# Expert dispatch in 256-row packs of one expert each, with paired row loads and the region padding moved to the sync queue

A Trainium2 kernel in raw Bass, reviewed for correctness before it was run.

## The reference

~~~python
import numpy as np
import jax
import jax.numpy as jnp
def _softmax(x, axis=-1):
    return jax.nn.softmax(x, axis=axis)
def _gelu(x):
    return jax.nn.gelu(x, approximate=True)
def _silu(x):
    return jax.nn.silu(x)
def _sigmoid(x):
    return jax.nn.sigmoid(x)
def _layernorm(x, axis=-1, eps=1e-05):
    m = jnp.mean(x, axis=axis, keepdims=True)
    v = jnp.var(x, axis=axis, keepdims=True)
    return (x - m) / jnp.sqrt(v + eps)
def _scatter_add(tgt, idx, src, axis=0):
    return tgt.at[idx].add(src)
def _segment_sum(src, seg, n):
    return jax.ops.segment_sum(src, seg, n)
kernel_name = 'mk_adj_ffn_d1_adj_r2_ceec9e'
def setup_inputs(seed: int=0):
    np.random.seed(seed)
    _w = jnp.asarray
    def _rec_inputs():
        import jax
        import jax.numpy as jnp
        _gk = jax.random.key(seed)
        x = -0.0005207 + 1.001 * jax.random.normal(jax.random.fold_in(_gk, 1), (8192, 128), jnp.float32)
        _a = jax.random.bernoulli(jax.random.fold_in(_gk, 2), 0.00195312, (8192, 8192))
        _a = jnp.logical_or(_a, jnp.swapaxes(_a, -1, -2))
        _a = jnp.logical_or(_a, jnp.eye(8192, dtype=bool))
        _af = _a.astype(jnp.float32)
        _af = _af * jax.random.uniform(jax.random.fold_in(_gk, 3), (8192, 8192), jnp.float32, 0.05, 2.05)
        adj = _af
        return (x, adj)
    x, adj = _rec_inputs()
    def _L0_gnn_setup():
        import jax, jax.numpy as jnp
        import numpy as np
        N = 4096
        D = 128
        CUTOFF = 1.0
        MU = 1.0
        SIGMA = 0.5
        def sensitivity(r, mu, sigma):
            return jnp.exp(-(1.0 / r - 1.0 / mu) ** 2 / (2.0 * sigma * sigma))
        key = jax.random.key(seed)
        k_z, k_d, k_w = jax.random.split(key, 3)
        z = jax.random.normal(k_z, (N, D), dtype=jnp.float32)
        dist_matrix = jax.random.uniform(k_d, (N, N), dtype=jnp.float32) * 2.0 + 0.05
        W = jax.random.normal(k_w, (D, D), dtype=jnp.float32)
        B = jnp.zeros((D,), dtype=jnp.float32)
        return {'z': z, 'dist_matrix': dist_matrix, 'W': W, 'B': B}
    _L0_gnn_all = _L0_gnn_setup()
    _L0_gnn_in = {k: v for k, v in _L0_gnn_all.items() if k in ('W', 'B')}
    del _L0_gnn_all
    def _L0_ffn_setup():
        import jax, jax.numpy as jnp
        import numpy as np
        B, S, H, F, E, K = (8, 2048, 128, 256, 16, 2)
        EPS = 1e-05
        key = jax.random.key(seed)
        ks = jax.random.split(key, 9)
        sc = 0.02
        return {'x': jax.random.normal(ks[0], (B, S, H), dtype=jnp.float32), 'gate_w': jax.random.normal(ks[1], (H, E), dtype=jnp.float32) * sc, 'gate_b': jnp.zeros((E,), dtype=jnp.float32), 'w1': jax.random.normal(ks[2], (E, H, F), dtype=jnp.float32) * sc, 'b1': jnp.zeros((E, F), dtype=jnp.float32), 'w2': jax.random.normal(ks[3], (E, F, H), dtype=jnp.float32) * sc, 'b2': jnp.zeros((E, H), dtype=jnp.float32), 'gamma': jnp.ones((H,), dtype=jnp.float32), 'beta': jnp.zeros((H,), dtype=jnp.float32)}
    _L0_ffn_all = _L0_ffn_setup()
    _L0_ffn_in = {k: v for k, v in _L0_ffn_all.items() if k in ('gate_w', 'gate_b', 'w1', 'b1', 'w2', 'b2', 'gamma', 'beta')}
    del _L0_ffn_all
    return {'x': x, 'adj': adj, 'L0_gnn_W': _L0_gnn_in['W'], 'L0_gnn_B': _L0_gnn_in['B'], 'L0_ffn_gate_w': _L0_ffn_in['gate_w'], 'L0_ffn_gate_b': _L0_ffn_in['gate_b'], 'L0_ffn_w1': _L0_ffn_in['w1'], 'L0_ffn_b1': _L0_ffn_in['b1'], 'L0_ffn_w2': _L0_ffn_in['w2'], 'L0_ffn_b2': _L0_ffn_in['b2'], 'L0_ffn_gamma': _L0_ffn_in['gamma'], 'L0_ffn_beta': _L0_ffn_in['beta']}
def reference(x, adj, L0_gnn_W, L0_gnn_B, L0_ffn_gate_w, L0_ffn_gate_b, L0_ffn_w1, L0_ffn_b1, L0_ffn_w2, L0_ffn_b2, L0_ffn_gamma, L0_ffn_beta):
    import jax
    import jax.numpy as jnp
    def _L0_gnn_ref(z, dist_matrix, W, B):
        import jax, jax.numpy as jnp
        import numpy as np
        N = 4096
        D = 128
        CUTOFF = 1.0
        MU = 1.0
        SIGMA = 0.5
        def sensitivity(r, mu, sigma):
            return jnp.exp(-(1.0 / r - 1.0 / mu) ** 2 / (2.0 * sigma * sigma))
        msg = z @ W + B
        sens = sensitivity(dist_matrix, MU, SIGMA)
        weights = jnp.where(dist_matrix < CUTOFF, sens, 0.0)
        return weights @ msg
    def _L0_ffn_ref(x, gate_w, gate_b, w1, b1, w2, b2, gamma, beta):
        import jax, jax.numpy as jnp
        import numpy as np
        B, S, H, F, E, K = (8, 2048, 128, 256, 16, 2)
        EPS = 1e-05
        gate_logits = x @ gate_w + gate_b
        topk_vals, topk_idx = jax.lax.top_k(gate_logits, K)
        topk_w = jax.nn.softmax(topk_vals, axis=-1)
        h = jax.nn.relu(jnp.einsum('bsh,ehf->bsef', x, w1) + b1)
        expert_out = jnp.einsum('bsef,efh->bseh', h, w2) + b2
        sel = jnp.take_along_axis(expert_out, topk_idx[:, :, :, None], axis=2)
        moe = jnp.sum(topk_w[..., None] * sel, axis=2)
        y = x + moe
        mu = jnp.mean(y, axis=-1, keepdims=True)
        var = jnp.var(y, axis=-1, keepdims=True)
        return (y - mu) / jnp.sqrt(var + EPS) * gamma + beta
    x = x + _L0_gnn_ref(_layernorm(x, axis=-1), adj, L0_gnn_W, L0_gnn_B)
    x = x + _L0_ffn_ref(_layernorm(x, axis=-1)[None], L0_ffn_gate_w, L0_ffn_gate_b, L0_ffn_w1, L0_ffn_b1, L0_ffn_w2, L0_ffn_b2, L0_ffn_gamma, L0_ffn_beta)[0]
    return x
_drawn_inputs = setup_inputs
def setup_inputs(seed=0):
    import zlib
    import numpy as np
    out = dict(_drawn_inputs(seed))
    spreads = {'L0_gnn_B': (0.0, 0.335),
     'L0_ffn_gate_b': (0.0, 0.8),
     'L0_ffn_b1': (0.0, 2.0),
     'L0_ffn_b2': (0.0, 2.0),
     'L0_ffn_gamma': (1.0, 0.6),
     'L0_ffn_beta': (0.0, 0.8)}
    factors = {'L0_ffn_gate_w': 8.0, 'L0_ffn_w1': 8.0, 'L0_ffn_w2': 8.0}
    for name, (base, spread) in spreads.items():
        noise = np.random.default_rng([zlib.crc32(name.encode()), seed]).standard_normal(out[name].shape)
        drawn = base * np.exp(spread * noise) if base else spread * noise
        out[name] = jnp.asarray(drawn.astype(out[name].dtype))
    for name, factor in factors.items():
        out[name] = (out[name] * factor).astype(out[name].dtype)
    return out
~~~

## The kernel before

This version passed the check below.

Parts that the change does not touch are left out, as marked.

~~~python
import concourse.bass as bass
from concourse import mybir
from contextlib import ExitStack
F32 = mybir.dt.float32
I32 = mybir.dt.int32
U32 = mybir.dt.uint32
ALU = mybir.AluOpType
ACT = mybir.ActivationFunctionType
AX = mybir.AxisListType
P = 128
EPS = 1e-5
TINY = 1e-18
def gnn_moe_kernel(nc, x, adj, gnn_w, gnn_b, gate_w, gate_b, w1, b1, w2, b2, gamma, beta, out):
    N, D = x.shape
    E, _, F = w1.shape
    FT = F // P
    K = 2
    TB = 4
    ROWS = TB * P
    GROUPS = N // ROWS
    JC = 512
    CHUNKS = N // JC
    RING = 8
    PAIRS = JC // (2 * P)
    PPG = CHUNKS * PAIRS
    WSLOTS = 2
    SQUARE_LEAD, LOG_LEAD, MASK_LEAD = 2, 4, 6
    assert PAIRS == 2 and CHUNKS % RING == 0 and RING % 2 == 0
    REGION = N + P
    TILES = K * N // P + E
    SPARE = E * REGION
    U = 4
    assert TILES % U == 0
    adj_v = adj.rearrange("(g b p) j -> p g b j", b=TB, p=P)
    out_v = out.rearrange("(g b p) d -> p g b d", b=TB, p=P)
    x_v = x.rearrange("(t p) d -> p t d", p=P)
    H = U // 2
    TURNS = TILES // U
    rows_in = nc.dram_tensor("rows_in", [SPARE + E * P, D], F32).ap()
    rows_out = nc.dram_tensor("rows_out", [TILES * P, D], F32).ap()
    results_v = rows_out.rearrange("(n u p) d -> p n u d", u=H, p=P)
    ctx = ExitStack()
    with ctx:
        def sb(name, shape, dt=F32):
            return ctx.enter_context(nc.sbuf_tensor(name, shape, dt))
        def sem(name):
            return ctx.enter_context(nc.semaphore(name))
        chunk = sb("chunk", [P, RING, TB, JC])
        wT = sb("wT", [P, WSLOTS, 2 * ROWS])
# ... lines 50 to 58 left out
        gb_bc = sb("gb_bc", [P, E])
        gamma_bc = sb("gamma_bc", [P, D])
        beta_bc = sb("beta_bc", [P, D])
        ident = sb("ident", [P, P])
        ones = sb("ones", [P, P])
        before = sb("before", [P, P])
        tiny = sb("tiny", [P, 1])
        minus2 = sb("minus2", [P, 1])
        eps = sb("eps", [P, 1])
        zeros = sb("zeros", [P, D])
        pool_carrier = sb("pool_carrier", [1, 3])
        carrier = sb("carrier", [1, 2])
        iota_e = sb("iota_e", [P, E])
        region0 = sb("region0", [P, E])
        y = sb("y", [P, TB, D])
        yT = sb("yT", [P, ROWS])
        accT = yT
        stats = sb("stats", [P, TB, 6])
        mv = sb("mv", [P, N // P, 2])
# ... lines 78 to 93 left out
        picked = sb("picked", [P, K, TB, E])
        rowf = sb("rowf", [P, K, TB])
        row_now = sb("row_now", [P, K, TB], I32)
        row_all = sb("row_all", [P, GROUPS, K * TB])
        nexts = sb("nexts", [P, E])
        ends = sb("ends", [1, E], I32)
        count = sb("count", [P, E])
        tiles_of = sb("tiles_of", [P, E])
        tiles_to = [sb(f"tiles_to{i}", [P, E]) for i in range(2)]
        steps128 = sb("steps128", [P, N // P])
        tile_no = sb("tile_no", [1, TILES])
        mv_now = sb("mv_now", [P, 2, TB, 2])
        w_tab = sb("w_tab", [1, H + TILES + U], I32)
        r_tab = sb("r_tab", [1, TILES], I32)
        ring = chunk[:, :, :, :].rearrange("p r b j -> p (r b j)")
        rin = ring[:, 0:U * D].rearrange("p (u d) -> p u d", u=U)
        rT = ring[:, 512:512 + U * P].rearrange("p (u d) -> p u d", u=U)
        hs = ring[:, 1024:1024 + U * F].rearrange("p (u f) -> p u f", u=U)
        hT = ring[:, 2048:2048 + U * F].rearrange("p (u f) -> p u f", u=U)
        ro = ring[:, 3072:3072 + U * D].rearrange("p (u d) -> p u d", u=U)
        back = [ring[:, 4096 + i * 1024:5120 + i * 1024].rearrange("p (k d) -> p k d", k=K * TB) for i in range(2)]
        zs = [ring[:, i:i + ROWS].rearrange("p (b d) -> p b d", b=TB) for i in (6144, 8192)]
        fin = [ring[:, 6656 + i * ROWS:6656 + (i + 1) * ROWS].rearrange("p (b d) -> p b d", b=TB) for i in range(2)]
        row_back = [ring[:, 7680 + i * K * TB:7680 + (i + 1) * K * TB].bitcast(I32) for i in range(2)]
        moved = ring[:, 13312:13312 + GROUPS * K * TB * (E - 1)].rearrange("p (r e) -> p r e", e=E - 1)
        move = ring[:, 15360:15360 + GROUPS * K * TB]
        many = ring[0:1, 8192:8192 + TILES * E].rearrange("p (t e) -> p t e", e=E)
        tile_e = ring[0:1, 11264:11264 + TILES]
        tile_s = ring[0:1, 11456:11456 + TILES]
        over = ring[:, 12288:12288 + E * (N // P)].rearrange("p (e k) -> p e k", e=E)
        tp = [ctx.enter_context(nc.psum_tensor(f"tp{i}", [P, 2 * ROWS], F32)) for i in range(2)]
        acc = ctx.enter_context(nc.psum_tensor("acc", [P, ROWS], F32))
        sp_ = [ctx.enter_context(nc.psum_tensor(f"spare{i}", [P, ROWS], F32)) for i in range(2)]
        misc = ctx.enter_context(nc.psum_tensor("misc", [P, ROWS], F32))
        bank_x = [tp[0][:, 0:ROWS], tp[1][:, 0:ROWS], acc[:, :], sp_[0][:, :]]
        bank_y = [tp[0][:, ROWS:2 * ROWS], tp[1][:, ROWS:2 * ROWS], misc[:, :], sp_[1][:, :]]
        loaded = [sem(f"chunk_loaded{i}") for i in range(RING)]
        weights_in = sem("weights_in")
        x_in = sem("x_in")
# ... lines 133 to 140 left out
        blank = sem("blank")
        zeros_ok = sem("zeros_ok")
        const_ok = sem("const_ok")
        vec = sem("vector_step")
# ... lines 145 to 155 left out
        diff_ready = sem("diff_ready")
        exp_ready = sem("exp_ready")
        rows_ready = sem("rows_ready")
        carried = sem("carried")
        scattered = sem("scattered")
        y_free = sem("y_free")
        table_ready = sem("table_ready")
        spare_zero = sem("spare_zero")
        padded = sem("padded")
        all_in = sem("all_in")
        rin_full = [sem(f"rin_full{u}") for u in range(U)]
        rin_turned = sem("rin_turned")
        rT_ready = sem("rT_ready")
        hid_full = sem("hid_full")
        hs_ready = sem("hs_ready")
        hid_turned = sem("hid_turned")
        hT_ready = sem("hT_ready")
        o_full = sem("o_full")
        ro_ready = sem("ro_ready")
        ro_out = [sem(f"ro_out{h}") for h in range(2)]
# ... lines 176 to 181 left out
        W_DMAS = 9
        POOL_CONSTS = 8
        CONSTS = POOL_CONSTS + 4
        MISC = 4
        SETUP_MISC = 2
        def row(t):
            return t.rearrange("(a d) -> a d", a=1).partition_broadcast(P)
        def tile_experts(n, engine):
            _, values = nc.values_load_multi_w_load_instructions(
                w_tab[0:1, bass.ds(n * U, H + U)], engines=[engine], min_val=0, max_val=E - 1)
            return values
        def rows(t, g):
            return t[:, bass.ds(g * TB, TB), :] if len(t.shape) == 3 else t[:, bass.ds(g * TB, TB)]
        @block.sync
        def _(sp):
            sp.dma_start(xs[:, :, :], x_v).then_inc(x_in, 16)
            def load(g, c):
                sp.dma_start(chunk[:, c % RING, :, :],
                             adj_v[:, g, :, c * JC:(c + 1) * JC]).then_inc(loaded[c % RING], 16)
            sp.dma_start(wgs[:, :], gnn_w).then_inc(x_in, 16)
            sp.dma_start(bg_bc[:, :], row(gnn_b)).then_inc(x_in, 16)
            for c in range(RING):
                load(0, c)
            for dst, src in ((gws[:, :], gate_w),
# ... lines 206 to 212 left out
                             (beta_bc[:, :], row(beta))):
                sp.dma_start(dst, src).then_inc(weights_in, 16)
            def group(g, last):
                for c in range(CHUNKS):
                    if last and c + RING >= CHUNKS:
                        break
                    sp.wait_ge(turned, (g * CHUNKS + c + 1) * PAIRS)
                    n = c + RING
                    load(g + n // CHUNKS, n % CHUNKS)
            with sp.Fori(0, GROUPS - 1) as g:
                group(g, False)
            group(GROUPS - 1, True)
            sp.wait_ge(table_ready, 1)
            sp.wait_ge(all_in, 1)
            with sp.Fori(0, TILES // U) as n:
                for u in range(U):
                    r = sp.value_load(r_tab[0:1, bass.ds(n * U + u, 1)], min_val=0, max_val=SPARE + (E - 1) * P)
                    sp.wait_ge(rin_turned, n * U + u + 1)
                    sp.dma_start(rin[:, u, :], rows_in[bass.ds(r, P), :]).then_inc(rin_full[u], 16)
            sp.sem_inc(fin_free, 2)
            with sp.Fori(0, GROUPS // 2) as n:
                for i in range(2):
                    sp.wait_ge(fin_ready, 2 * n + i + 1)
                    sp.dma_start(out_v[:, 2 * n + i, :, :], fin[i]).then_inc(stored[i], 16)
                for i in range(2):
                    sp.wait_ge(stored[i], (n + 1) * 16)
                    sp.sem_inc(fin_free, 1)
            for i in range(2):
                sp.wait_ge(stored[i], GROUPS // 2 * 16)
        @block.gpsimd
        def _(pool):
            pool.memset(ident[:, :], 0.0).then_inc(blank, 1)
            pool.memset(before[:, :], 1.0).then_inc(blank, 1)
            pool.memset(ones[:, :], 1.0).then_inc(const_ok, 1)
            pool.memset(tiny[:, :], TINY).then_inc(const_ok, 1)
            pool.memset(zeros[:, :], 0.0).then_inc(zeros_ok, 1)
            pool.memset(pool_carrier[:, :], 0.0).then_inc(zeros_ok, 1)
            pool.iota(iota_e[:, :], pattern=[[1, E]], base=0, channel_multiplier=0,
                      allow_small_or_imprecise_dtypes=True).then_inc(const_ok, 1)
            pool.iota(region0[:, :], pattern=[[REGION, E]], base=0, channel_multiplier=0,
                      allow_small_or_imprecise_dtypes=True).then_inc(const_ok, 1)
            pool.iota(steps128[:, :], pattern=[[P, N // P]], base=0, channel_multiplier=0,
                      allow_small_or_imprecise_dtypes=True).then_inc(const_ok, 1)
            pool.iota(tile_no[:, :], pattern=[[1, TILES]], base=0, channel_multiplier=0,
                      allow_small_or_imprecise_dtypes=True).then_inc(const_ok, 1)
            pool.wait_ge(blank, 2)
            pool.affine_select(out=ident[:, :], in_=ident[:, :], compare_op=ALU.not_equal, fill=1.0,
                               base=0, pattern=[[-1, P]], channel_multiplier=1).then_inc(const_ok, 1)
            pool.affine_select(out=before[:, :], in_=before[:, :], compare_op=ALU.is_gt, fill=0.0,
                               base=0, pattern=[[1, P]], channel_multiplier=-1).then_inc(const_ok, 1)
            pool.wait_ge(zeros_ok, 2)
            for e in range(E):
                pool.dma_start(rows_in[SPARE + e * P:SPARE + (e + 1) * P, :], zeros[:, :]).then_inc(spare_zero, 16)
            def carry():
                pool.tensor_tensor(pool_carrier[0:1, 0:1], pool_carrier[0:1, 1:2], pool_carrier[0:1, 2:3],
                                   ALU.mult).then_inc(carried, 1)
            pool.sem_inc(y_free, 1)
            pool.sem_inc(carried, 1)
            with pool.Fori(0, GROUPS) as g:
                pool.wait_ge(carried, g + 1)
                pool.wait_ge(rows_ready, g + 1)
                carry()
                for k in range(K):
                    for b in range(TB):
                        pool.indirect_dma_start(
                            rows_in, bass.IndirectOffsetOnAxis(row_now[:, k, b:b + 1].bitcast(U32), 0),
                            y[:, b, :], None).then_inc(scattered, 16)
                pool.wait_ge(scattered, (g + 1) * K * TB * 16)
                pool.sem_inc(y_free, 1)
            pool.wait_ge(table_ready, 1)
            with pool.Fori(0, E) as e:
                end = pool.value_load(ends[0:1, bass.ds(e, 1)], min_val=0, max_val=SPARE - P)
                pool.dma_start(rows_in[bass.ds(end, P), :], zeros[:, :]).then_inc(padded, 16)
            pool.wait_ge(padded, E * 16)
            pool.wait_ge(spare_zero, E * 16)
            pool.sem_inc(all_in, 1)
            with pool.Fori(0, TURNS) as n:
                for h in range(2):
                    pool.wait_ge(ro_ready, n * U + (h + 1) * H)
                    pool.dma_start(results_v[:, bass.ds(2 * n + h, 1), :, :].rearrange("p a u d -> p (a u) d"),
                                   ro[:, h * H:(h + 1) * H, :]).then_inc(ro_out[h], 16)
            with pool.Fori(0, GROUPS // 2) as n:
                for i in range(2):
                    pool.wait_ge(carried, GROUPS + 2 * n + i + 1)
                    pool.wait_ge(idx_ready, 2 * n + i + 1)
                    carry()
                    for kb in range(K * TB):
                        pool.indirect_dma_start(
                            back[i][:, kb, :], None, rows_out,
                            bass.IndirectOffsetOnAxis(row_back[i][:, kb:kb + 1].bitcast(U32), 0)).then_inc(back_in[i], 16)
        @block.scalar
        def _(act):
            act.preload_act_table_set("natural_log_exp_and_others")
            act.sem_inc(weighted, 2)
            act.wait_ge(const_ok, CONSTS)
            def two(c):
# ... lines 309 to 342 left out
            invert(0, 0)
            with act.Fori(0, GROUPS) as g:
                guess(g, 0)
            log(0, 2)
            invert(0, 2)
            group(0, False, False)
            with act.Fori(1, GROUPS - 1) as g:
                group(g, True, False)
            group(GROUPS - 1, True, True)
            for m in range(PPG):
                gate_slot(GROUPS - 1, m)
            def copy_rows(n, h):
                for i in range(H):
                    u = (h % 2) * H + i
                    act.wait_ge(rin_turned, U + n * U + h * H + i + 1)
                    act.activation(rT[:, u, :], bank_x[u][:, 0:P], ACT.Copy).then_inc(rT_ready, 1)
            def relu_hidden(n, h):
# ... lines 360 to 369 left out
            copy_rows(0, 0)
            with act.Fori(0, TURNS - 1) as n:
                step(n, False)
            step(TURNS - 1, True)
            def first_norm(g, i, first=False):
                if not first:
# ... lines 376 to 389 left out
            guess(2 * GROUPS, 0)
            with act.Fori(0, GROUPS // 2 - 1) as n:
                for i in range(2):
                    second_norm(2 * n + i, i)
# ... lines 394 to 399 left out
        def _(dve):
            steps = [0]
            def plain_next():
                dve.tensor_copy(carrier[0:1, 1:2], carrier[0:1, 0:1])
            def link(ins, base, plain=False):
                steps[0] += 1
                ins.then_inc(vec, 1)
# ... lines 407 to 411 left out
            def mask(g, c):
                dve.wait_ge(loaded[c % RING], (g * (CHUNKS // RING) + c // RING + 1) * 16)
                dve.scalar_tensor_tensor(out=slot(c), in0=slot(c), scalar=1.0, in1=slot(c),
                                         op0=ALU.is_lt, op1=ALU.mult).then_inc(masked, 1)
            def square(g, c):
                dve.wait_ge(inverted, g * (CHUNKS // 2) + c // 2 + 1)
                dve.scalar_tensor_tensor(out=slot(c), in0=slot(c), scalar=2.0, in1=slot(c),
                                         op0=ALU.subtract, op1=ALU.mult).then_inc(squared, 1)
            def rows_stats(src, i, base):
                plain_next()
                for b in range(TB):
                    ins = dve.bn_stats(stats[:, b, :], src[:, b, :])
                link(ins, base, plain=True)
                for b in range(TB):
                    ins = dve.bn_aggr(mv_now[:, i, b, :], stats[:, b, :])
# ... lines 427 to 434 left out
            def normalise(src, dst):
# ... lines 436 to 438 left out
                ins.then_inc(ln_ready, 1)
            dve.memset(w_tab[:, :], 0).then_inc(const_ok, 1)
            dve.memset(minus2[:, :], -2.0).then_inc(const_ok, 1)
            dve.memset(eps[:, :], EPS).then_inc(const_ok, 1)
            dve.memset(carrier[:, :], 0.0).then_inc(const_ok, 1)
            dve.wait_ge(const_ok, CONSTS)
            for c in range(3):
                mask(0, c)
            dve.sem_inc(misc_read, 1)
            dve.wait_ge(x_in, 3 * 16)
            NORM_STEPS = 5
            def keep_group(g, more):
# ... lines 451 to 459 left out
                dve.tensor_tensor(rows(msg, g), misc[:, :].rearrange("p (b d) -> p b d", b=TB),
                                  bg_bc[:, :].unsqueeze(1).to_broadcast([P, TB, D]), ALU.add).then_inc(misc_read, 1)
            rows_stats(rows(xs, 0), 0, 0)
            refine(0, 0, 0)
            normalise(rows(xs, 0), y)
            with dve.Fori(0, GROUPS - 1) as g:
                keep_group(g, True)
            keep_group(GROUPS - 1, False)
# ... lines 468 to 472 left out
            SETUP_ALL = GROUPS * NORM_STEPS
            GATE_STEPS = 11
            dve.tensor_copy(nexts[:, :], region0[:, :]).then_inc(vec, 1)
            dve.wait_ge(vec, SETUP_ALL + 1)
            def spread(t, shape):
                return t.to_broadcast(shape)
            def gate_sum(g):
                dve.wait_ge(added, (g + 1) * PPG + WSLOTS)
# ... lines 481 to 486 left out
            def gate_slot(g, m):
# ... lines 488 to 491 left out
                if m == 2:
                    steps[0] = 0
                    dve.wait_ge(misc_full, results + 1)
                    dve.tensor_tensor(rows(xs, g), misc[:, :].rearrange("p (b d) -> p b d", b=TB),
                                      rows(xs, g), ALU.add).then_inc(misc_read, 1)
                if m == 3:
                    dve.wait_ge(misc_read, 1 + results + 1)
                    rows_stats(rows(xs, g), 0, base)
                if m == 6:
                    refine(GROUPS + g, 0, base)
                    dve.wait_ge(y_free, g + 1)
                    normalise(rows(xs, g), y)
                    dve.tensor_copy(rows(mv, g), mv_now[:, 0, :, :])
# ... lines 505 to 508 left out
                if m == 11:
                    dve.wait_ge(misc_full, results + 3)
                    dve.tensor_tensor(logits[:, :, :], misc[:, 0:TB * E].rearrange("p (b e) -> p b e", b=TB),
                                      gb_bc[:, :].unsqueeze(1).to_broadcast([P, TB, E]), ALU.add).then_inc(misc_read, 1)
                if m == 12:
                    dve.wait_ge(misc_read, 1 + results + 3)
# ... lines 515 to 524 left out
                if m == 14:
                    need()
                    dve.tensor_tensor(dv[:, :], top8[:, :, 1], top8[:, :, 0], ALU.subtract).then_inc(diff_ready, 1)
                    done(dve.tensor_copy(idxf[:, :, :], idx8[:, :, 0:K]))
                if m == 15:
                    need()
                    for k in range(K):
                        ins = dve.tensor_tensor(hot[:, k, :, :], iota_e[:, :].unsqueeze(1).to_broadcast([P, TB, E]),
                                                idxf[:, :, k:k + 1].to_broadcast([P, TB, E]), ALU.is_equal)
                    done(ins)
                if m == 16:
                    need()
                    dve.tensor_tensor(both[:, :, :], hot[:, 0, :, :], hot[:, 1, :, :], ALU.add).then_inc(hot_ready, 1)
                if m == 19:
                    dve.wait_ge(misc_full, results + 4)
                    done(dve.tensor_tensor(rank[:, :, :], misc[:, 0:TB * E].rearrange("p (b e) -> p b e", b=TB),
                                           nexts[:, :].unsqueeze(1).to_broadcast([P, TB, E]), ALU.add))
                if m == 20:
                    need()
                    dve.tensor_tensor(nexts[:, :], misc[:, TB * E:(TB + 1) * E], nexts[:, :], ALU.add).then_inc(misc_read, 1)
                    done(dve.tensor_tensor(picked[:, :, :, :], hot[:, :, :, :],
                                           rank[:, :, :].unsqueeze(1).to_broadcast([P, K, TB, E]), ALU.mult))
                if m == 21:
                    need()
                    done(dve.reduce_sum(rowf[:, :, :], picked[:, :, :, :], AX.X))
                if m == 22:
                    need()
                    dve.tensor_copy(row_all[:, bass.ds(g, 1), :].rearrange("p a k -> p (a k)"),
                                    rowf[:, :, :].rearrange("p k b -> p (k b)"))
                    dve.tensor_copy(row_now[:, :, :], rowf[:, :, :]).then_inc(rows_ready, 1)
                if m == 23:
                    dve.wait_ge(exp_ready, g + 1)
                    done(dve.tensor_scalar(dv[:, :], ed[:, :], 1.0, None, ALU.add))
                if m == 24:
                    need()
                    done(dve.reciprocal(dv[:, :], dv[:, :]))
                if m == 25:
                    need()
                    dve.tensor_copy(rows(share, g)[:, :, 0], dv[:, :])
                    done(dve.tensor_tensor(rows(share, g)[:, :, 1], ed[:, :], dv[:, :], ALU.mult))
                if m == 26:
                    need()
                    assert steps[0] == NORM_STEPS + GATE_STEPS
            def group(g, gate, last):
                if gate:
# ... lines 570 to 577 left out
            group(0, False, False)
            with dve.Fori(1, GROUPS - 1) as g:
                group(g, True, False)
            group(GROUPS - 1, True, True)
            gate_sum(GROUPS - 1)
            for m in range(PPG):
                gate_slot(GROUPS - 1, m)
            base = gate_base(GROUPS)
            steps[0] = 0
            link(dve.tensor_copy(ends[:, :], nexts[0:1, :]), base)
            link(dve.tensor_tensor(count[:, :], nexts[:, :], region0[:, :], ALU.subtract), base)
            NB = N // P
            link(dve.tensor_tensor(over, count[:, :].unsqueeze(2).to_broadcast([P, E, NB]),
                                   steps128[:, :].unsqueeze(1).to_broadcast([P, E, NB]), ALU.is_gt), base)
            link(dve.reduce_sum(tiles_of[:, :], over, AX.X), base)
            upto, step = tiles_of, 1
            while step < E:
                to = tiles_to[0] if upto is not tiles_to[0] else tiles_to[1]
                dve.tensor_copy(to[:, 0:step], upto[:, 0:step])
                link(dve.tensor_tensor(to[:, step:E], upto[:, step:E], upto[:, 0:E - step], ALU.add), base)
                upto, step = to, 2 * step
            link(dve.tensor_tensor(many, upto[0:1, :].unsqueeze(1).to_broadcast([1, TILES, E]),
                                   tile_no[:, :].unsqueeze(2).to_broadcast([1, TILES, E]), ALU.is_le), base)
            link(dve.reduce_sum(tile_e, many, AX.X), base)
            link(dve.tensor_tensor(many, many, tiles_of[0:1, :].unsqueeze(1).to_broadcast([1, TILES, E]), ALU.mult), base)
            link(dve.reduce_sum(tile_s, many, AX.X), base)
            link(dve.tensor_tensor(tile_s, tile_no[:, :], tile_s, ALU.subtract), base)
            link(dve.tensor_scalar(w_tab[:, H:H + TILES], tile_e, float(E - 1), None, ALU.min), base)
            link(dve.tensor_scalar(tile_e, tile_e, float(REGION), None, ALU.mult), base)
            dve.scalar_tensor_tensor(out=r_tab[:, :], in0=tile_s, scalar=float(P), in1=tile_e,
                                     op0=ALU.mult, op1=ALU.add).then_inc(table_ready, 1)
            dve.wait_ge(table_ready, 1)
            link(dve.scalar_tensor_tensor(out=shift_all[:, :], in0=mv[:, :, 0], scalar=-1.0, in1=rstd[:, :],
                                          op0=ALU.mult, op1=ALU.mult), base)
            dve.sem_inc(z_free, 1)
            link(dve.tensor_scalar(tiles_of[:, :], tiles_of[:, :], float(P), -float(REGION), ALU.mult, ALU.add), base)
            rows_flat = row_all[:, :, :].rearrange("p g k -> p (g k)")
            wide = [P, GROUPS * K * TB, E - 1]
            link(dve.tensor_tensor(moved, rows_flat.unsqueeze(2).to_broadcast(wide),
                                   region0[:, 1:E].unsqueeze(1).to_broadcast(wide), ALU.is_ge), base)
            link(dve.tensor_tensor(moved, moved, tiles_of[:, 0:E - 1].unsqueeze(1).to_broadcast(wide), ALU.mult), base)
            link(dve.reduce_sum(move, moved, AX.X), base)
            link(dve.tensor_tensor(rows_flat, rows_flat, move, ALU.add), base)
            def bias_hidden(n, h):
                for i in range(H):
                    u = (h % 2) * H + i
                    e = experts[h * H + i + H]
                    dve.wait_ge(hid_full, n * U + h * H + i + 1)
                    dve.tensor_tensor(hs[:, u, :], bank_y[u][:, P:P + F],
                                      b1_bc[:, bass.ds(e, 1), :].rearrange("p a f -> p (a f)"), ALU.add).then_inc(hs_ready, 1)
            def bias_output(n, h, first=False):
                for i in range(H):
                    u = (h % 2) * H + i
                    e = experts[h * H + i + H]
                    dve.wait_ge(o_full, n * U + h * H + i + 1)
                    if i == 0 and not first:
                        dve.wait_ge(ro_out[h % 2], (n + h) * 16)
                    dve.tensor_tensor(ro[:, u, :], bank_y[u][:, 0:D],
                                      b2_bc[:, bass.ds(e, 1), :].rearrange("p a d -> p (a d)"), ALU.add).then_inc(ro_ready, 1)
            experts = []
            def step(n, kind):
                experts[:] = tile_experts(n, mybir.EngineType.DVE)
                bias_hidden(n, 0)
                if kind != "first":
# ... lines 642 to 645 left out
            step(1, "second")
            with dve.Fori(2, TURNS) as n:
                step(n, "middle")
            experts[:] = tile_experts(TURNS, mybir.EngineType.DVE)
            bias_output(TURNS, -1)
            for h in range(2):
                dve.wait_ge(ro_out[h], TURNS * 16)
            for i in range(2):
                dve.tensor_copy(row_back[i], row_all[:, i, :]).then_inc(idx_ready, 1)
            LIST_STEPS = steps[0]
            last_base = base + LIST_STEPS
            COMBINE_STEPS, TURN_STEPS = 3, 9
            def combine(g, i, n, more, base):
# ... lines 659 to 661 left out
                for k in range(K):
                    for b in range(TB):
                        ins = dve.scalar_tensor_tensor(out=z[:, b, :], in0=back[i][:, k * TB + b, :],
                                                       scalar=rows(share, g)[:, b, k:k + 1], in1=z[:, b, :],
                                                       op0=ALU.mult, op1=ALU.add)
                    link(ins, base)
                if more:
                    dve.tensor_copy(row_back[i], row_all[:, bass.ds(g + 2, 1), :].rearrange("p a k -> p (a k)")).then_inc(idx_ready, 1)
                rows_stats(z, i, base)
            def to_scalar(i):
                dve.scalar_tensor_tensor(out=shift[:, i, :], in0=mv_now[:, i, :, 0], scalar=-1.0, in1=rs[:, i, :],
                                         op0=ALU.mult, op1=ALU.mult).then_inc(rs_ready, 1)
            def finish(g, i, base):
                z = zs[i]
                dve.wait_ge(zn_ready, g + 1)
                link(dve.tensor_tensor(z, z, gamma_bc[:, :].unsqueeze(1).to_broadcast([P, TB, D]), ALU.mult), base)
                link(dve.tensor_tensor(z, z, beta_bc[:, :].unsqueeze(1).to_broadcast([P, TB, D]), ALU.add), base)
                dve.wait_ge(fin_free, g + 1)
                dve.tensor_tensor(fin[i], z, rows(xs, g), ALU.add).then_inc(fin_ready, 1)
            def last_turn(g, i, n, more):
                base = last_base + COMBINE_STEPS + g * TURN_STEPS
# ... lines 683 to 686 left out
                finish(g, i, base)
                assert steps[0] == TURN_STEPS
            steps[0] = 0
            combine(0, 0, 0, True, last_base)
            with dve.Fori(0, GROUPS // 2 - 2) as n:
                last_turn(2 * n, 0, n, True)
                last_turn(2 * n + 1, 1, n, True)
# ... lines 694 to 703 left out
        def _(pe):
            pe.sem_inc(added, WSLOTS)
            pe.wait_ge(const_ok, CONSTS)
            pe.wait_ge(x_in, 3 * 16)
            def turn_rows():
                for b in range(TB):
                    ins = pe.transpose(misc[:, b * P:(b + 1) * P], y[:, b, :], ident[:, :])
                ins.then_inc(misc_full, 1)
            with pe.Fori(0, GROUPS) as g:
                pe.wait_ge(ln_ready, g + 1)
                turn_rows()
# ... lines 715 to 778 left out
            group(0, False, False)
            with pe.Fori(1, GROUPS - 1) as g:
                group(g, True, False)
            g = GROUPS - 1
# ... lines 783 to 787 left out
            gate_ranks(g)
            pe.sem_inc(rin_turned, U)
            pe.wait_ge(misc_read, 1 + SETUP_MISC * GROUPS + GROUPS * MISC)
            pe.wait_ge(table_ready, 1)
            def turn_tile(n, h, first=False):
                for i in range(H):
                    u = (h % 2) * H + i
                    if not first:
                        pe.wait_ge(hT_ready, n * U + h * H + i + 1 - U)
                    pe.wait_ge(rin_full[u], (n + 1 + h // 2) * 16)
                    pe.transpose(bank_x[u][:, 0:P], rin[:, u, :], ident[:, :]).then_inc(rin_turned, 1)
            def hidden(n, h, first=False):
                for i in range(H):
                    u = (h % 2) * H + i
                    e = experts[h * H + i + H]
                    if not first:
                        pe.wait_ge(ro_ready, n * U + h * H + i + 1 - U)
                    pe.wait_ge(rT_ready, n * U + h * H + i + 1)
                    pe.matmul(bank_y[u][:, P:P + F], rT[:, u, :],
                              w1s[:, bass.ds(e, 1), :].rearrange("p a f -> p (a f)"),
                              start=True, stop=True).then_inc(hid_full, 1)
            def turn_hidden(n, h):
                for i in range(H):
                    u = (h % 2) * H + i
                    pe.wait_ge(hs_ready, n * U + h * H + i + 1)
                    for t in range(FT):
                        ins = pe.transpose(bank_x[u][:, P + t * P:P + (t + 1) * P], hs[:, u, t * P:(t + 1) * P],
                                           ident[:, :])
                    ins.then_inc(hid_turned, 1)
            def output(n, h):
                for i in range(H):
                    u = (h % 2) * H + i
                    e = experts[h * H + i + H]
                    pe.wait_ge(hT_ready, n * U + h * H + i + 1)
                    for t in range(FT):
                        ins = pe.matmul(bank_y[u][:, 0:D], hT[:, u, t * P:(t + 1) * P],
                                        w2s[:, t, bass.ds(e, 1), :].rearrange("p a d -> p (a d)"),
                                        start=(t == 0), stop=(t == FT - 1))
                    ins.then_inc(o_full, 1)
            experts = []
            def step(n, kind):
                experts[:] = tile_experts(n, mybir.EngineType.PE)
                hidden(n, 0, kind == "first")
                if kind != "first":
# ... lines 832 to 840 left out
            step(0, "first")
            with pe.Fori(1, TURNS - 1) as n:
                step(n, "middle")
            step(TURNS - 1, "last")
            experts[:] = tile_experts(TURNS, mybir.EngineType.PE)
            output(TURNS, -1)
_INS = ['x', 'adj', 'L0_gnn_W', 'L0_gnn_B', 'L0_ffn_gate_w', 'L0_ffn_gate_b', 'L0_ffn_w1', 'L0_ffn_b1',
        'L0_ffn_w2', 'L0_ffn_b2', 'L0_ffn_gamma', 'L0_ffn_beta']
_OUTS = [((8192, 128), 'float32')]
def kernel(**inputs):
    import numpy as _np
    import concourse.bacc as _bacc
    from concourse import mybir as _mybir
    from concourse.bass_utils import run_bass_kernel_spmd as _run
    nc = _bacc.Bacc("TRN2", target_bir_lowering=False, num_devices=1)
    arrays, args = {}, []
    for name in _INS:
        a = _np.ascontiguousarray(inputs[name])
        arrays[f"in_{name}_dram"] = a
        args.append(nc.dram_tensor(f"in_{name}_dram", a.shape, _mybir.dt.from_np(a.dtype), kind="ExternalInput").ap())
    for i, (shape, dtype) in enumerate(_OUTS):
        dt = _mybir.dt.from_np(_np.dtype(dtype))
        args.append(nc.dram_tensor(f"out_{i}_dram", shape, dt, kind="ExternalOutput").ap())
# ... lines 864 to 868 left out
~~~

## The change

The routed rows are now handled in packs of two 128-row tiles that always share one expert, so a turn needs three expert indices instead of six and two row loads instead of four. Regions, spare rows, the pack tables and the result buffer are resized to the 256-row unit. Padding of each expert's region moves from the GpSimd queue to the sync queue and starts when the region ends are known, before the tables are built. The sync engine then waits directly for the scatters, the spare zeros and the padding before it loads packs.

~~~diff
--- before.py
+++ after.py
@@ -25,20 +25,21 @@
     PPG = CHUNKS * PAIRS
     WSLOTS = 2
     SQUARE_LEAD, LOG_LEAD, MASK_LEAD = 2, 4, 6
     assert PAIRS == 2 and CHUNKS % RING == 0 and RING % 2 == 0
-    REGION = N + P
-    TILES = K * N // P + E
+    U = 4
+    H = U // 2
+    PR = H * P
+    REGION = N + PR
+    PACKS = K * N // PR + E
+    TURNS = PACKS // 2
+    assert PACKS % 2 == 0
     SPARE = E * REGION
-    U = 4
-    assert TILES % U == 0
     adj_v = adj.rearrange("(g b p) j -> p g b j", b=TB, p=P)
     out_v = out.rearrange("(g b p) d -> p g b d", b=TB, p=P)
     x_v = x.rearrange("(t p) d -> p t d", p=P)
-    H = U // 2
-    TURNS = TILES // U
-    rows_in = nc.dram_tensor("rows_in", [SPARE + E * P, D], F32).ap()
-    rows_out = nc.dram_tensor("rows_out", [TILES * P, D], F32).ap()
+    rows_in = nc.dram_tensor("rows_in", [SPARE + E * PR, D], F32).ap()
+    rows_out = nc.dram_tensor("rows_out", [PACKS * PR, D], F32).ap()
     results_v = rows_out.rearrange("(n u p) d -> p n u d", u=H, p=P)
     ctx = ExitStack()
     with ctx:
         def sb(name, shape, dt=F32):
@@ -64,9 +65,9 @@
         before = sb("before", [P, P])
         tiny = sb("tiny", [P, 1])
         minus2 = sb("minus2", [P, 1])
         eps = sb("eps", [P, 1])
-        zeros = sb("zeros", [P, D])
+        zeros = sb("zeros", [P, H, D])
         pool_carrier = sb("pool_carrier", [1, 3])
         carrier = sb("carrier", [1, 2])
         iota_e = sb("iota_e", [P, E])
         region0 = sb("region0", [P, E])
@@ -99,13 +100,13 @@
         ends = sb("ends", [1, E], I32)
         count = sb("count", [P, E])
         tiles_of = sb("tiles_of", [P, E])
         tiles_to = [sb(f"tiles_to{i}", [P, E]) for i in range(2)]
-        steps128 = sb("steps128", [P, N // P])
-        tile_no = sb("tile_no", [1, TILES])
+        pack_steps = sb("pack_steps", [P, N // PR])
+        pack_no = sb("pack_no", [1, PACKS])
         mv_now = sb("mv_now", [P, 2, TB, 2])
-        w_tab = sb("w_tab", [1, H + TILES + U], I32)
-        r_tab = sb("r_tab", [1, TILES], I32)
+        w_tab = sb("w_tab", [1, 1 + PACKS + 2], I32)
+        r_tab = sb("r_tab", [1, PACKS], I32)
         ring = chunk[:, :, :, :].rearrange("p r b j -> p (r b j)")
         rin = ring[:, 0:U * D].rearrange("p (u d) -> p u d", u=U)
         rT = ring[:, 512:512 + U * P].rearrange("p (u d) -> p u d", u=U)
         hs = ring[:, 1024:1024 + U * F].rearrange("p (u f) -> p u f", u=U)
@@ -116,12 +117,12 @@
         fin = [ring[:, 6656 + i * ROWS:6656 + (i + 1) * ROWS].rearrange("p (b d) -> p b d", b=TB) for i in range(2)]
         row_back = [ring[:, 7680 + i * K * TB:7680 + (i + 1) * K * TB].bitcast(I32) for i in range(2)]
         moved = ring[:, 13312:13312 + GROUPS * K * TB * (E - 1)].rearrange("p (r e) -> p r e", e=E - 1)
         move = ring[:, 15360:15360 + GROUPS * K * TB]
-        many = ring[0:1, 8192:8192 + TILES * E].rearrange("p (t e) -> p t e", e=E)
-        tile_e = ring[0:1, 11264:11264 + TILES]
-        tile_s = ring[0:1, 11456:11456 + TILES]
-        over = ring[:, 12288:12288 + E * (N // P)].rearrange("p (e k) -> p e k", e=E)
+        many = ring[0:1, 8192:8192 + PACKS * E].rearrange("p (t e) -> p t e", e=E)
+        tile_e = ring[0:1, 11264:11264 + PACKS]
+        tile_s = ring[0:1, 11456:11456 + PACKS]
+        over = ring[:, 12288:12288 + E * (N // PR)].rearrange("p (e k) -> p e k", e=E)
         tp = [ctx.enter_context(nc.psum_tensor(f"tp{i}", [P, 2 * ROWS], F32)) for i in range(2)]
         acc = ctx.enter_context(nc.psum_tensor("acc", [P, ROWS], F32))
         sp_ = [ctx.enter_context(nc.psum_tensor(f"spare{i}", [P, ROWS], F32)) for i in range(2)]
         misc = ctx.enter_context(nc.psum_tensor("misc", [P, ROWS], F32))
@@ -161,10 +162,10 @@
         y_free = sem("y_free")
         table_ready = sem("table_ready")
         spare_zero = sem("spare_zero")
         padded = sem("padded")
-        all_in = sem("all_in")
-        rin_full = [sem(f"rin_full{u}") for u in range(U)]
+        ends_ready = sem("ends_ready")
+        rin_full = [sem(f"rin_full{h}") for h in range(2)]
         rin_turned = sem("rin_turned")
         rT_ready = sem("rT_ready")
         hid_full = sem("hid_full")
         hs_ready = sem("hs_ready")
@@ -187,9 +188,9 @@
         def row(t):
             return t.rearrange("(a d) -> a d", a=1).partition_broadcast(P)
         def tile_experts(n, engine):
             _, values = nc.values_load_multi_w_load_instructions(
-                w_tab[0:1, bass.ds(n * U, H + U)], engines=[engine], min_val=0, max_val=E - 1)
+                w_tab[0:1, bass.ds(n * 2, 3)], engines=[engine], min_val=0, max_val=E - 1)
             return values
         def rows(t, g):
             return t[:, bass.ds(g * TB, TB), :] if len(t.shape) == 3 else t[:, bass.ds(g * TB, TB)]
         @block.sync
@@ -221,15 +222,24 @@
                     load(g + n // CHUNKS, n % CHUNKS)
             with sp.Fori(0, GROUPS - 1) as g:
                 group(g, False)
             group(GROUPS - 1, True)
+            sp.wait_ge(ends_ready, 1)
+            sp.wait_ge(zeros_ok, 2)
+            with sp.Fori(0, E) as e:
+                end = sp.value_load(ends[0:1, bass.ds(e, 1)], min_val=0, max_val=SPARE - PR)
+                sp.dma_start(rows_in[bass.ds(end, PR), :].rearrange("(u p) d -> p u d", p=P),
+                             zeros[:, :, :]).then_inc(padded, 16)
             sp.wait_ge(table_ready, 1)
-            sp.wait_ge(all_in, 1)
-            with sp.Fori(0, TILES // U) as n:
-                for u in range(U):
-                    r = sp.value_load(r_tab[0:1, bass.ds(n * U + u, 1)], min_val=0, max_val=SPARE + (E - 1) * P)
-                    sp.wait_ge(rin_turned, n * U + u + 1)
-                    sp.dma_start(rin[:, u, :], rows_in[bass.ds(r, P), :]).then_inc(rin_full[u], 16)
+            sp.wait_ge(y_free, GROUPS + 1)
+            sp.wait_ge(spare_zero, E * 16)
+            sp.wait_ge(padded, E * 16)
+            with sp.Fori(0, TURNS) as n:
+                for h in range(2):
+                    r = sp.value_load(r_tab[0:1, bass.ds(2 * n + h, 1)], min_val=0, max_val=SPARE + (E - 1) * PR)
+                    sp.wait_ge(rin_turned, n * U + (h + 1) * H)
+                    sp.dma_start(rin[:, h * H:(h + 1) * H, :],
+                                 rows_in[bass.ds(r, PR), :].rearrange("(u p) d -> p u d", p=P)).then_inc(rin_full[h], 16)
             sp.sem_inc(fin_free, 2)
             with sp.Fori(0, GROUPS // 2) as n:
                 for i in range(2):
                     sp.wait_ge(fin_ready, 2 * n + i + 1)
@@ -244,26 +254,27 @@
             pool.memset(ident[:, :], 0.0).then_inc(blank, 1)
             pool.memset(before[:, :], 1.0).then_inc(blank, 1)
             pool.memset(ones[:, :], 1.0).then_inc(const_ok, 1)
             pool.memset(tiny[:, :], TINY).then_inc(const_ok, 1)
-            pool.memset(zeros[:, :], 0.0).then_inc(zeros_ok, 1)
+            pool.memset(zeros[:, :, :], 0.0).then_inc(zeros_ok, 1)
             pool.memset(pool_carrier[:, :], 0.0).then_inc(zeros_ok, 1)
             pool.iota(iota_e[:, :], pattern=[[1, E]], base=0, channel_multiplier=0,
                       allow_small_or_imprecise_dtypes=True).then_inc(const_ok, 1)
             pool.iota(region0[:, :], pattern=[[REGION, E]], base=0, channel_multiplier=0,
                       allow_small_or_imprecise_dtypes=True).then_inc(const_ok, 1)
-            pool.iota(steps128[:, :], pattern=[[P, N // P]], base=0, channel_multiplier=0,
+            pool.iota(pack_steps[:, :], pattern=[[PR, N // PR]], base=0, channel_multiplier=0,
                       allow_small_or_imprecise_dtypes=True).then_inc(const_ok, 1)
-            pool.iota(tile_no[:, :], pattern=[[1, TILES]], base=0, channel_multiplier=0,
+            pool.iota(pack_no[:, :], pattern=[[1, PACKS]], base=0, channel_multiplier=0,
                       allow_small_or_imprecise_dtypes=True).then_inc(const_ok, 1)
             pool.wait_ge(blank, 2)
             pool.affine_select(out=ident[:, :], in_=ident[:, :], compare_op=ALU.not_equal, fill=1.0,
                                base=0, pattern=[[-1, P]], channel_multiplier=1).then_inc(const_ok, 1)
             pool.affine_select(out=before[:, :], in_=before[:, :], compare_op=ALU.is_gt, fill=0.0,
                                base=0, pattern=[[1, P]], channel_multiplier=-1).then_inc(const_ok, 1)
             pool.wait_ge(zeros_ok, 2)
             for e in range(E):
-                pool.dma_start(rows_in[SPARE + e * P:SPARE + (e + 1) * P, :], zeros[:, :]).then_inc(spare_zero, 16)
+                pool.dma_start(rows_in[SPARE + e * PR:SPARE + (e + 1) * PR, :].rearrange("(u p) d -> p u d", p=P),
+                               zeros[:, :, :]).then_inc(spare_zero, 16)
             def carry():
                 pool.tensor_tensor(pool_carrier[0:1, 0:1], pool_carrier[0:1, 1:2], pool_carrier[0:1, 2:3],
                                    ALU.mult).then_inc(carried, 1)
             pool.sem_inc(y_free, 1)
@@ -278,15 +289,8 @@
                             rows_in, bass.IndirectOffsetOnAxis(row_now[:, k, b:b + 1].bitcast(U32), 0),
                             y[:, b, :], None).then_inc(scattered, 16)
                 pool.wait_ge(scattered, (g + 1) * K * TB * 16)
                 pool.sem_inc(y_free, 1)
-            pool.wait_ge(table_ready, 1)
-            with pool.Fori(0, E) as e:
-                end = pool.value_load(ends[0:1, bass.ds(e, 1)], min_val=0, max_val=SPARE - P)
-                pool.dma_start(rows_in[bass.ds(end, P), :], zeros[:, :]).then_inc(padded, 16)
-            pool.wait_ge(padded, E * 16)
-            pool.wait_ge(spare_zero, E * 16)
-            pool.sem_inc(all_in, 1)
             with pool.Fori(0, TURNS) as n:
                 for h in range(2):
                     pool.wait_ge(ro_ready, n * U + (h + 1) * H)
                     pool.dma_start(results_v[:, bass.ds(2 * n + h, 1), :, :].rearrange("p a u d -> p (a u) d"),
@@ -583,35 +587,35 @@
             for m in range(PPG):
                 gate_slot(GROUPS - 1, m)
             base = gate_base(GROUPS)
             steps[0] = 0
-            link(dve.tensor_copy(ends[:, :], nexts[0:1, :]), base)
+            dve.tensor_copy(ends[:, :], nexts[0:1, :]).then_inc(ends_ready, 1)
             link(dve.tensor_tensor(count[:, :], nexts[:, :], region0[:, :], ALU.subtract), base)
-            NB = N // P
+            NB = N // PR
             link(dve.tensor_tensor(over, count[:, :].unsqueeze(2).to_broadcast([P, E, NB]),
-                                   steps128[:, :].unsqueeze(1).to_broadcast([P, E, NB]), ALU.is_gt), base)
+                                   pack_steps[:, :].unsqueeze(1).to_broadcast([P, E, NB]), ALU.is_gt), base)
             link(dve.reduce_sum(tiles_of[:, :], over, AX.X), base)
             upto, step = tiles_of, 1
             while step < E:
                 to = tiles_to[0] if upto is not tiles_to[0] else tiles_to[1]
                 dve.tensor_copy(to[:, 0:step], upto[:, 0:step])
                 link(dve.tensor_tensor(to[:, step:E], upto[:, step:E], upto[:, 0:E - step], ALU.add), base)
                 upto, step = to, 2 * step
-            link(dve.tensor_tensor(many, upto[0:1, :].unsqueeze(1).to_broadcast([1, TILES, E]),
-                                   tile_no[:, :].unsqueeze(2).to_broadcast([1, TILES, E]), ALU.is_le), base)
+            link(dve.tensor_tensor(many, upto[0:1, :].unsqueeze(1).to_broadcast([1, PACKS, E]),
+                                   pack_no[:, :].unsqueeze(2).to_broadcast([1, PACKS, E]), ALU.is_le), base)
             link(dve.reduce_sum(tile_e, many, AX.X), base)
-            link(dve.tensor_tensor(many, many, tiles_of[0:1, :].unsqueeze(1).to_broadcast([1, TILES, E]), ALU.mult), base)
+            link(dve.tensor_tensor(many, many, tiles_of[0:1, :].unsqueeze(1).to_broadcast([1, PACKS, E]), ALU.mult), base)
             link(dve.reduce_sum(tile_s, many, AX.X), base)
-            link(dve.tensor_tensor(tile_s, tile_no[:, :], tile_s, ALU.subtract), base)
-            link(dve.tensor_scalar(w_tab[:, H:H + TILES], tile_e, float(E - 1), None, ALU.min), base)
+            link(dve.tensor_tensor(tile_s, pack_no[:, :], tile_s, ALU.subtract), base)
+            link(dve.tensor_scalar(w_tab[:, 1:1 + PACKS], tile_e, float(E - 1), None, ALU.min), base)
             link(dve.tensor_scalar(tile_e, tile_e, float(REGION), None, ALU.mult), base)
-            dve.scalar_tensor_tensor(out=r_tab[:, :], in0=tile_s, scalar=float(P), in1=tile_e,
+            dve.scalar_tensor_tensor(out=r_tab[:, :], in0=tile_s, scalar=float(PR), in1=tile_e,
                                      op0=ALU.mult, op1=ALU.add).then_inc(table_ready, 1)
             dve.wait_ge(table_ready, 1)
             link(dve.scalar_tensor_tensor(out=shift_all[:, :], in0=mv[:, :, 0], scalar=-1.0, in1=rstd[:, :],
                                           op0=ALU.mult, op1=ALU.mult), base)
             dve.sem_inc(z_free, 1)
-            link(dve.tensor_scalar(tiles_of[:, :], tiles_of[:, :], float(P), -float(REGION), ALU.mult, ALU.add), base)
+            link(dve.tensor_scalar(tiles_of[:, :], tiles_of[:, :], float(PR), -float(REGION), ALU.mult, ALU.add), base)
             rows_flat = row_all[:, :, :].rearrange("p g k -> p (g k)")
             wide = [P, GROUPS * K * TB, E - 1]
             link(dve.tensor_tensor(moved, rows_flat.unsqueeze(2).to_broadcast(wide),
                                    region0[:, 1:E].unsqueeze(1).to_broadcast(wide), ALU.is_ge), base)
@@ -620,16 +624,16 @@
             link(dve.tensor_tensor(rows_flat, rows_flat, move, ALU.add), base)
             def bias_hidden(n, h):
                 for i in range(H):
                     u = (h % 2) * H + i
-                    e = experts[h * H + i + H]
+                    e = experts[h + 1]
                     dve.wait_ge(hid_full, n * U + h * H + i + 1)
                     dve.tensor_tensor(hs[:, u, :], bank_y[u][:, P:P + F],
                                       b1_bc[:, bass.ds(e, 1), :].rearrange("p a f -> p (a f)"), ALU.add).then_inc(hs_ready, 1)
             def bias_output(n, h, first=False):
                 for i in range(H):
                     u = (h % 2) * H + i
-                    e = experts[h * H + i + H]
+                    e = experts[h + 1]
                     dve.wait_ge(o_full, n * U + h * H + i + 1)
                     if i == 0 and not first:
                         dve.wait_ge(ro_out[h % 2], (n + h) * 16)
                     dve.tensor_tensor(ro[:, u, :], bank_y[u][:, 0:D],
@@ -793,14 +797,14 @@
                 for i in range(H):
                     u = (h % 2) * H + i
                     if not first:
                         pe.wait_ge(hT_ready, n * U + h * H + i + 1 - U)
-                    pe.wait_ge(rin_full[u], (n + 1 + h // 2) * 16)
+                    pe.wait_ge(rin_full[h % 2], (n + 1 + h // 2) * 16)
                     pe.transpose(bank_x[u][:, 0:P], rin[:, u, :], ident[:, :]).then_inc(rin_turned, 1)
             def hidden(n, h, first=False):
                 for i in range(H):
                     u = (h % 2) * H + i
-                    e = experts[h * H + i + H]
+                    e = experts[h + 1]
                     if not first:
                         pe.wait_ge(ro_ready, n * U + h * H + i + 1 - U)
                     pe.wait_ge(rT_ready, n * U + h * H + i + 1)
                     pe.matmul(bank_y[u][:, P:P + F], rT[:, u, :],
@@ -816,9 +820,9 @@
                     ins.then_inc(hid_turned, 1)
             def output(n, h):
                 for i in range(H):
                     u = (h % 2) * H + i
-                    e = experts[h * H + i + H]
+                    e = experts[h + 1]
                     pe.wait_ge(hT_ready, n * U + h * H + i + 1)
                     for t in range(FT):
                         ins = pe.matmul(bank_y[u][:, 0:D], hT[:, u, t * P:(t + 1) * P],
                                         w2s[:, t, bass.ds(e, 1), :].rearrange("p a d -> p (a d)"),
~~~

## The check

The check is the build for the chip, then a run in the instruction-level simulator with its race detector on. The run must end, and the outputs must be finite and agree with the reference within bounds. The ways it can end:

A. it passes
B. a data race: two accesses to the same memory (SBUF, PSUM or DRAM) that nothing orders, a PSUM bank conflict among them
C. a semaphore race: a wait that different increments can meet, or an increment or clear that is not ordered with a wait and can change what the wait sees
D. deadlock or hang: instructions wait on each other for ever, whether the build finds the cycle, the simulator stops, or the run times out
E. NaN or inf turns up in an output or on the way
F. wrong values: finite, but they differ from the reference by more than the check allows
G. a read of memory that was never written or still holds another tile's data, or an access out of bounds
H. the build refuses the kernel: no space, an operand or instruction that the hardware rules do not allow, or a check of the builder such as low-precision accumulation
I. the chip stops the program with an error

## The review, before the run

**Sizes.** `PR` = 256, `REGION` = 8448, `PACKS` = 64 + 16 = 80, `TURNS` = 40, `SPARE` = 135168.
- The sum of ceil(c/256) over 16 experts totalling 16384 rows lies between 64 and 79, so 80 packs suffice.
- A surplus pack gets `tile_e` = 16 and an offset of at most 79 − 64 = 15. Its row is at most `SPARE + 15*PR`, which equals `max_val`, and `rows_in` has `E*PR` spare rows.
- A region holds at most 8192 rows, so `pack_steps` needs 32 entries, which is `N // PR`.
- All row numbers stay far below 2^24 and are exact in fp32.

**Padding.** `end` is at most 15·8448 + 8192 = `SPARE - PR`. A write of `PR` rows therefore stays inside its own region and always reaches the end of the last partial pack. No pack reads an unwritten row.

**Expert table.** `w_tab[:, 1:1 + PACKS]` is read as three values from `2n`, so `experts[h + 1]` is pack `2n + h` for h = −1, 0, 1. The final `tile_experts(TURNS, ...)` reads 80..82 of 83 entries, and `experts[0]` is pack 79. The untouched cells were set by `memset`.

**Row mapping.**
- The load puts row `r + u*128 + p` in `rin[p, h*H+u]`.
- `results_v` writes `(2n+h)*256 + u*128 + p`.
- The remap adds `tiles_of*PR - REGION` per earlier region. All three agree.

**Semaphores.**
- `rin_turned` starts at 4. The load of turn n, half h waits for `n*U + (h+1)*H`: 2, 4, 6, 8 and so on. Each half is thus overwritten only after both of its transposes.
- `rin_full[h]` rises by 16 per turn. The transposes wait for `(n + 1 + h // 2) * 16` on `h % 2`, and two loads of one half are never in flight together.
- `y_free` gets 1 + 16 increments, all from Pool, each of the 16 after its `scattered` wait. The sync engine's `GROUPS + 1` is reachable and covers every scatter.
- `padded` and `spare_zero` are each waited for at their full total of 256.
- `ends_ready` follows the copy itself. Dropping that `link` lowers the step count by one, but `LIST_STEPS = steps[0]` is computed from it. `count` reads only `nexts` and `region0`, so it needs no wait on `ends`.
- The wait on `zeros_ok` covers the enlarged `zeros` before the sync queue reads it.

**Waiting cycles.** The sync engine has issued every chunk load before it waits for `ends_ready`. The vector engine needs nothing more from sync to get there, and neither do Pool's scatters. Pool's removed `table_ready` wait is implied by `ro_ready`.

**Buffers.** The ring aliases only shrink: `many` ends at 9472 and `over` at 12800. `rin` still waits for `table_ready` and for PE's initial `rin_turned`. The extra 512 bytes per partition in `zeros` are more than repaid by the smaller tables. The split rearrange of a dynamic slice is an ordinary [128, 2, 128] pattern.

**Least trusted place.** The padding stores on sync are ordered with scatters of groups 0 to 14 through `dve.wait_ge(y_free, g + 1)`. They are not ordered with the scatter of group 15, which may still be in flight.
- The bytes are disjoint: scattered rows lie below `end`, and padding starts at `end`.
- Only a detector that charges an indirect store with all of `rows_in` would object.
- The earlier version already left the spare-zero stores and the eight scatters of a group unordered by any semaphore, and it passed. All of those shared the Pool queue, though, so a little doubt remains. The Trainium skill's page "DMA: Bandwidth & Descriptors" says that a shared queue does not order two DMAs, so exact footprints are the likelier explanation.

Omitted lines could still name `TILES` or another renamed object, but every visible use was changed.

Chances: A 78%, B 10%, C 2%, D 2%, E 1%, F 2%, G 2%, H 3%, I 0%.

Forecast: A

## The result

The version passed the check.

## Why

The version passed the check. The places below carried the most risk.

**Reading packs after all writes to `rows_in`.** Three kinds of store fill the buffer: the scatters, the spare zeros and the region padding. The sync engine waits for each total before its first load.
- `sp.wait_ge(y_free, GROUPS + 1)` needs 17. Pool gives one before its loop and one per group, each after `pool.wait_ge(scattered, (g + 1) * K * TB * 16)`. Waiting for `GROUPS` alone would have let loads start while the last group's scatters were in flight.
- `spare_zero` and `padded` are each waited for at `E * 16` = 256, the increments of 16 stores. These waits replace `all_in`.

**Padding beside the last scatter.** Sync starts padding on `ends_ready`, which comes after the last group's `rows_ready` increment. Nothing makes it wait for that group's scatters. Scattered rows of a region lie below its `end` and padding begins at `end`, so the bytes are disjoint. The race detector did not object. The pass does not tell whether the detector compares exact rows or spares this pair for another reason.

**Room for the padding.** A region holds at most 8192 rows and `REGION` is `N + PR` = 8448, so 256 rows from any `end` stay inside the region. The greatest `end` is 15·8448 + 8192 = 134912 = `SPARE - PR`, the bound in the `value_load`. With `REGION` left at `N + P`, a region of more than 8064 rows would have zeroed rows of the next one. The average load is 1024 rows, so these inputs might not have shown that slip.

**Surplus packs.** The 16384 assignments need 64 to 79 packs, and 80 run. A surplus pack gets `tile_e` = 16 and at most `tile_s` = 15, so its load starts at row `SPARE + 15*PR` at most, which is `max_val`. The spare area of `E * PR` rows is zeroed. Sized with `P`, it could have been overrun: a surplus pack with `tile_s` of 8 or more would end past `E * P` rows.

**Reuse of `rin`.** PE starts `rin_turned` at 4. Loads wait for 2 and 4 in the first turn, then 6 and 8. Six means that both transposes of half 0 are done. A wait for `n * U + h * H + 1` would have let the load overwrite the second tile of a half before it was turned. On the reading side both transposes of a half wait for the same `(n + 1 + h // 2) * 16` on `rin_full[h % 2]`. The next load of that half cannot start before those transposes, so increments of two loads never mix.

**Expert table.** `w_tab` has 83 entries, with pack k at entry 1 + k. The read of three from `2n` gives packs 2n − 1, 2n and 2n + 1, and `experts[h + 1]` picks them for h = −1, 0, 1. The last read, entries 80 to 82, finds pack 79 first. An offset left at `H` would have given each pack after the first the expert of the pack before it, which is wrong wherever the expert changes.

**Row order.** The load and `results_v` both use pack, then `u`, then `p`, and the remap adds `PR` per pack and subtracts `REGION` per region. One unit left at `P` would have sent rows elsewhere.

**Step counts.** The copy into `ends` no longer adds to `vec`, and it no longer passes through `link` either, so the counter and `steps[0]` drop together. `LIST_STEPS = steps[0]` carries that on.

The evidence does not settle regions near 8192 rows (no run with such loads is shown), nor whether the change is faster.

## On a chip

The padding stores and the last group's scatters may be in flight together on a chip. By the code they touch different rows of 512 bytes, and the Trainium skill's page "DMA: Bandwidth & Descriptors" gives 512 bytes as the size below which the DMA engine reads, modifies and writes; row alignment in HBM is not shown. No chip run is shown, so timing and that overlap there are not run.

## The review in hindsight

The forecast of A was right. What decided it was closing each resized quantity with its extreme value: 134912 for `end`, `SPARE + 15*PR` for a surplus pack, entries 80..82 of 83 for the last expert read, and 2, 4, 6, 8 for the reuse of `rin`.

The review named the padding beside the scatters of group 15 as the place to trust least. It gave B 10% there on a question about the detector, since it had already shown the bytes to be disjoint. The pass agrees with that row argument. It does not prove the review's further guess that the detector uses exact footprints.

The table offsets, the row mapping and the dropped `link` were each traced to a line, and none of them needed the result to stand.

## What to carry to other kernels

When the unit of a blocked layout grows, list every place that held the old unit: region slack, spare area, load bounds, table offsets, the inverse mapping and semaphore thresholds. Check each at its extreme, because ordinary inputs may not reach it.

When one handover semaphore is replaced by direct waits, count every producer's total, including increments given before the loop. Where a store is moved to another queue, look for accesses that the old queue's waits ordered, and where that order is gone restore a wait or check that the bytes are disjoint and that no write is below the size at which the DMA engine reads, modifies and writes.
